# A change to a kernel

A Trainium2 kernel in raw Bass. Each change is traced through the code before it is run; then its result is given, and at the end why.

## The inputs

From the reference program:

~~~python
kernel_name = 'mk_gnn_resnorm_d4_gnn_r16_982e66'
~~~

The reference program's inputs, by name, type and shape:

~~~text
x: float32 [3125, 128]
src: int32 [103125]
dst: int32 [103125]
edge_type_3: int32 [103125]
L0_gnn_W: float32 [3, 128, 128]
L0_gnn_a_src: float32 [3, 128]
L0_gnn_a_dst: float32 [3, 128]
L0_gnn_b: float32 [3, 128]
L1_gnn_g_in: float32 [128]
L1_gnn_be_in: float32 [128]
L1_gnn_w1: float32 [128, 256]
L1_gnn_b1: float32 [256]
L1_gnn_g1: float32 [256]
L1_gnn_be1: float32 [256]
L1_gnn_w2: float32 [256, 128]
L1_gnn_b2: float32 [128]
L1_gnn_g2: float32 [128]
L1_gnn_be2: float32 [128]
L2_gnn_W: float32 [3, 128, 128]
L2_gnn_att_src: float32 [3, 4, 32]
L2_gnn_att_dst: float32 [3, 4, 32]
L2_gnn_bias: float32 [3, 128]
L2_gnn_rel_w: float32 [3]
L3_gnn_wq: float32 [128, 128]
L3_gnn_bq: float32 [128]
L3_gnn_wk: float32 [128, 128]
L3_gnn_bk: float32 [128]
L3_gnn_wv: float32 [128, 128]
L3_gnn_bv: float32 [128]
L3_gnn_wo: float32 [128, 128]
L3_gnn_bo: float32 [128]
L3_gnn_w1: float32 [128, 512]
L3_gnn_b1: float32 [512]
L3_gnn_w2: float32 [512, 128]
L3_gnn_b2: float32 [128]
L3_gnn_g1: float32 [128]
L3_gnn_be1: float32 [128]
L3_gnn_g2: float32 [128]
L3_gnn_be2: float32 [128]
~~~

## The kernel

This version passes the check below. Parts that the changes do not touch are left out, as marked.

~~~python
from contextlib import ExitStack
import concourse.bass as bass
from concourse import mybir
F32 = mybir.dt.float32
F16 = mybir.dt.float16
BF16 = mybir.dt.bfloat16
I32 = mybir.dt.int32
U32 = mybir.dt.uint32
ALU = mybir.AluOpType
ACT = mybir.ActivationFunctionType
AX = mybir.AxisListType
N = 3125
P = 125
NB = N // P
D = 128
PAD = 128
ROWS = 128
E = 103125
CH = P
NCH = E // CH
R = 3
DG = 5
# ... lines 23 to 25 left out
SUB = 25
# ... lines 27 to 29 left out
STAGES = 3
EPS = 1e-5
ROUND = 12582912.0
class Chain:
    def __init__(self, eng, sem, base=0):
        self.eng, self.sem, self.n, self.base = eng, sem, 0, base
# ... lines 36 to 47 left out
def prepare(nc, K, S):
# ... lines 49 to 51 left out
    with ExitStack() as ctx:
        sb = lambda name, shape, dt: ctx.enter_context(nc.sbuf_tensor(name, shape, dt))
# ... lines 54 to 57 left out
        top = sb("subtop", [P, NCH // SUB], F32)
# ... lines 59 to 67 left out
        rows = sb("rows_of", [P, DG], U32)
# ... lines 69 to 85 left out
        with nc.Block() as block:
# ... lines 87 to 224 left out
            def _(pe):
                pe.wait_ge(own, 1)
                for c in range(NCH // SUB):
                    pe.wait_ge(compared, c + 1)
                    for n, (c0, c1) in enumerate(((0, CUT), (CUT, P))):
                        ins = pe.matmul(K.ps[0:P, 5 + n, 0:(c1 - c0) * DG], ones[:], above[:, c, c0 * DG:c1 * DG],
                                        start=(c == 0), stop=(c == NCH // SUB - 1))
                        if c == NCH // SUB - 1:
                            ins.then_inc(counted, 1)
                pe.wait_ge(made, 3)
                pe.wait_ge(consts, 80)
                for k in range(6):
                    pe.transpose(K.ps[:, k // 3, (k % 3) * D:(k % 3 + 1) * D], K.wext[:, k, 0:D],
                                 K.ident[:]).then_inc(wturned, 1)
                pe.wait_ge(filled, 27)
# ... lines 240 to 243 left out
                for j in range(DG):
                    for w in range(WIN):
                        for k in range(2):
                            n = 2 * w + k
                            pe.transpose(K.ps[0:P, j, n * P:(n + 1) * P], win[:, j, w, :, k],
                                         K.ident[0:P, 0:P]).then_inc(turned, 1)
@phase
def count_edges(nc, K, S):
    OHS = 5
# ... lines 253 to 255 left out
    ADDED = (3, 8, 13, 18, 23)
    with ExitStack() as ctx:
        sb = lambda name, shape, dt: ctx.enter_context(nc.sbuf_tensor(name, shape, dt))
        lo1 = sb("lo1", [P, P // DG, PAD, WIN], BF16)
# ... lines 260 to 268 stand in the diff
                with pool.Fori(0, NB) as i:
                    pool.wait_ge(moved, 5 * i + 7)
                    for own in [stage[0:P, bass.ds(i % STAGES, 1), r, bass.ds(i, 1), 0:P] for r in range(R)] + \
                            [total[0:P, bass.ds(i % 2, 1), bass.ds(i, 1), 0:P]]:
                        own = own.rearrange("p a h d -> p (a h) d")
                        pool.tensor_tensor(own, own, K.ident16[0:P, 0:P].unsqueeze(1), ALU.add).then_inc(diag, 1)
            @block.vector
            def _(v):
                wide = v.value_load(K.wide[0:1, 0:1], min_val=0, max_val=1)
                with v.If(wide < 1):
                    with v.Fori(0, NB) as i:
                        for b in range(P // DG):
                            v.wait_ge(counted, i * (P // DG) + b + 1)
# ... lines 282 to 290 left out
                            ins.then_inc(hot, 1)
                with v.Else():
                    with v.Fori(0, NG // OHS) as i:
                        for s in range(OHS):
                            with v.Fori(0, STEPS) as c:
                                v.wait_ge(wide_used, i * (OHS * STEPS) + s * STEPS + c + 1)
                                base = K.group_base[:, bass.ds(i * OHS + s, 1)]
                                for w in range(SLOTS):
                                    v.tensor_scalar(lo_wide[:, w], K.iota_col[:, 0:PAD],
                                                    K.keys[:, bass.ds(c * SLOTS + w, 1), 0], None, ALU.is_equal)
                                    ins = v.tensor_scalar(col1[:, w], K.iota_col[:], base,
# ... lines 302 to 307 stand in the diff
                pe.sem_inc(moved, 1)
                def add_up(i, n, own=True):
                    slot, q = (i % STAGES, n - 1) if own else ((i + STAGES - 1) % STAGES, 4)
                    pe.wait_ge(taken, i * (P // DG) + 5 * n + OHS)
                    pe.wait_ge(moved, 5 * i + n + 1)
                    for half, (h0, h1) in enumerate(HALVES):
                        for r in range(R):
                            ins = pe.matmul(K.ps[0:P, OHS + half, 0:(h1 - h0) * NB], K.ident16[0:P, 0:P],
                                            stage[0:P, bass.ds(slot, 1), r, h0:h1, bass.ds(25 * q, 25)]
                                            .rearrange("p a h d -> p (a h) d"), start=(r == 0), stop=(r == R - 1))
                    ins.then_inc(summed, 1)
                wide = pe.value_load(K.wide[0:1, 0:1], min_val=0, max_val=1)
                with pe.If(wide < 1):
                    with pe.Fori(0, NB) as i:
                        for b in range(P // DG):
                            s = b % OHS
                            pe.wait_ge(hot, i * (P // DG) + b + 1)
                            pe.wait_ge(taken, i * (P // DG) + b + 1)
# ... lines 326 to 328 left out
                            ins.then_inc(counted, 1)
                            if b in ADDED:
                                add_up(i, ADDED.index(b), own=(b != ADDED[0]))
                with pe.Else():
                    pe.sem_inc(wide_used, 1)
                    def five_groups(i):
                        for s in range(OHS):
                            pe.wait_ge(taken, i * OHS + s + 1)
                            pe.matmul(K.ps[:, s, :], K.zeros[0:P, 0:128], K.zeros[0:P], start=True, stop=True)
                            with pe.Fori(0, STEPS) as c:
                                pe.wait_ge(wide_hot, i * (OHS * STEPS) + s * STEPS + c + 1)
# ... lines 340 to 342 left out
                                ins.then_inc(wide_used, 1)
                            pe.matmul(K.ps[:, s, 0:128], K.zeros[0:P, 0:128], K.zeros[0:P, 0:128], start=False, stop=False,
                                      skip_group_check=True).then_inc(counted, 1)
                    with pe.Fori(0, NB) as i:
                        add_up(i, 0, own=False)
                        with pe.Fori(0, 4) as q:
                            five_groups(i * 5 + q)
# ... lines 350 to 355 stand in the diff
                def move_total(i, n):
                    act.wait_ge(summed, 5 * i + n + 1)
                    if n == 1:
                        act.wait_ge(stored, 64 * i + 64 * (STAGES - 1))
                    slot, q = (i % 2, n - 1) if n else ((i + 1) % 2, 4)
                    for half, (h0, h1) in enumerate(HALVES):
                        ins = act.activation(total[0:P, bass.ds(slot, 1), h0:h1, 25 * q:25 * q + 25]
# ... lines 363 to 365 left out
                    ins.then_inc(moved, 1)
                with act.Fori(0, NB) as i:
                    act.wait_ge(stored, 64 * i + 64)
                    for b in range(P // DG):
                        act.wait_ge(counted, i * (P // DG) + b + 1 + OHS)
                        dst = stage[0:P, bass.ds(i % STAGES, 1), :, :, DG * b:DG * (b + 1)]
                        act.activation(dst.rearrange("p a r h d -> p (a r h) d"),
                                       K.ps[0:P, b % OHS, 0:GW].rearrange("p (x d) -> p x d", d=DG),
                                       ACT.Copy).then_inc(taken, 1)
# ... lines 375 to 380 stand in the diff
                with sp.Fori(0, NB) as i:
                    sp.wait_ge(diag, 4 * i + 4)
                    sp.wait_ge(stored, 64 * i + 64 * STAGES)
                    for r in range(R):
                        sp.dma_start(K.counts[r, :, bass.ds(i, 1)].rearrange("p a h d -> p (a h d)"),
# ... lines 386 to 392 stand in the diff
    with nc.Block() as block:
        @block.tensor
        def _(pe):
            for k in range(NB):
                pe.transpose(K.ps[:, k // 4, (k % 4) * P:(k % 4 + 1) * P], src[0:P, k, 0:D],
                             K.ident[0:P, 0:P]).then_inc(turned, 1)
        def move(eng, bank):
            eng.wait_ge(turned, min(4 * bank + 4, NB))
            w = min(4 * P, N - 4 * P * bank)
            out, got = dst[:, 4 * P * bank:4 * P * bank + w], K.ps[:, bank, 0:w]
            return out, got
        @block.vector
        def _(v):
            for bank in range(0, 7, 2):
                out, got = move(v, bank)
                v.tensor_copy(out, got)
        @block.scalar
        def _(act):
            for bank in range(1, 7, 2):
                out, got = move(act, bank)
                act.activation(out, got, ACT.Copy)
@phase
def batch_norm(nc, K, S, tag, z, out, g=None, b=None, relu=False, rows=None, bias=None):
    with ExitStack() as ctx:
        sb = lambda name, shape, dt: ctx.enter_context(nc.sbuf_tensor(tag + name, shape, dt))
        st = sb("st", [D, 7, 6], F32)
        mv = sb("mv", [D, 2], F32)
        sc = sb("sc", [D, 2], F32)
        own, rstd, turned, filled_v, filled_a = (S(tag + "_" + n) for n in
                                                 ("own", "rstd", "turned", "filledv", "filleda"))
        with nc.Block() as block:
            def bank(eng, m):
# ... lines 425 to 434 left out
            def _(v):
# ... lines 436 to 455 left out
                half = 1700
# ... lines 457 to 460 left out
            def _(act):
# ... lines 462 to 468 left out
                act.activation(out[:, 1700:N], z[:, 1700:N], ACT.Relu if relu else ACT.Identity,
                               bias=sc[:, 1:2], scale=sc[:, 0:1])
@phase
def rows_norm(nc, K, S, tag, x, cols=None, dst=None, store=None):
    PIECES = ((0, 12), (12, 20), (20, NB))
    by_act = lambda k: k < 16 or k == 24
    with ExitStack() as ctx:
        sb = lambda name, shape, dt: ctx.enter_context(nc.sbuf_tensor(tag + name, shape, dt))
        st = sb("st", [P, NB, 6], F32)
        mv = sb("mv", [P, NB, 2], F32)
        shift = sb("shift", [P, NB], F32)
        summed, own, known, rstd, scaled, by_a, by_v, turned, stored = (S(tag + "_" + n) for n in (
# ... lines 481 to 484 left out
        with nc.Block() as block:
# ... lines 486 to 503 left out
            def _(v):
                link = Chain(v, own)
                def statistics(p):
                    k0, k1 = PIECES[p]
                    for k in range(k0, k1):
                        if cols is not None:
                            v.wait_ge(summed, min(k // 4 * 4 + 4, NB))
                        ins = v.bn_stats(st[:, k], read(k))
                    link(ins)
                    for k in range(k0, k1):
                        ins = v.bn_aggr(mv[:, k], st[:, k])
                    link(ins)
                    v.tensor_scalar(mv[:, k0:k1, 1], mv[:, k0:k1, 1], EPS, None, ALU.add).then_inc(known, 1)
                def scale(p):
# ... lines 518 to 537 left out
            def _(act):
                for p, (k0, k1) in enumerate(PIECES):
# ... lines 540 to 542 left out
                    for k in range(k0, k1):
                        if by_act(k):
                            act.activation(x[:, k], read(k), ACT.Identity, bias=shift[:, k:k + 1],
                                           scale=mv[:, k, 1:2]).then_inc(by_a, 1)
# ... lines 547 to 551 left out
            if store is not None:
                @block.sync
                def _(sp):
                    rows = store.rearrange("(b p) f -> p b f", p=P)
# ... lines 556 to 561 left out
class Scores:
    def __init__(self, sb, S, H, F, hx, rooms):
        self.H, self.F, self.W, self.sign, self.hx = H, F, D + 2 * H, 1.0 if H == 1 else -1.0, hx
# ... lines 565 to 574 left out
        self.top = sb("top", [P, 1], F32)
        self.thr = sb("thr", [P, 2, NB, H], F32)
# ... lines 577 to 603 left out
    def factors(self, v, link):
        H, F, FH, hx, u, val, thr, gmax = self.H, self.F, D // self.H, self.hx, self.u, self.val, self.thr, self.gmax
# ... lines 606 to 632 left out
    def values(self, v, q):
# ... lines 634 to 639 left out
        v.tensor_scalar(val[:, :, :, 1, FH:FH + 1], self.u[:, 0, s].unsqueeze(3), self.sign * TOP, None, ALU.mult
# ... lines 641 to 643 left out
                               ALU.mult).then_inc(self.vals_ready, 1)
    def low(self, v, q):
        s = slice(5 * q, 5 * q + 5)
        v.wait_ge(self.part, q + 1)
# ... lines 648 to 671 stand in the diff
            else:
                eng.wait_ge(used, 25 * g + 50)
# ... lines 674 to 684 stand in the diff
                    first = sp.snap(5 * g)
                    ready_first(sp, first)
                    for c in range(5):
                        sp.wait_ge(used, 25 * g + 5 * c + 5)
                        sp.dma_start(ct[:, c], counts[:, bass.ds(first, 5), 5 * c:5 * c + 5]).then_inc(landed[c], 16)
            @block.scalar
            def _(act):
# ... lines 692 to 705 stand in the diff
                    act.wait_ge(Q.adp, m + 1)
                    act.activation(ad[:, 4 * m:4 * m + n, 0:P], K.ps[0:P, m, 0:n * P].rearrange("p (b c) -> p b c", c=P),
# ... lines 708 to 714 stand in the diff
                    step(0, s)
                    if s in HIGH_AFTER:
                        Q.high(act, HIGH_AFTER[s])
                for s in range(AHEAD):
                    step(1, s)
                for b in range(5):
                    drain(0, b)
# ... lines 722 to 738 stand in the diff
                v.sem_inc(drained, 5)
                v.sem_inc(below, 5)
                def products(g, s):
# ... lines 742 to 748 stand in the diff
                    v.tensor_tensor(sel[:, s % 5, 1], ct[0:P, s // 5, :, s % 5], sel[:, s % 5, 0], ALU.subtract
                                    ).then_inc(masked, 1)
                def step(g, s):
                    products(g, s)
                    rest(*((g, s - 1) if s else (g - 1, NB - 1)))
                def drain(g, b):
                    sums_complete(v, g, b)
                    v.wait_ge(half, 5 * g + b + 1)
# ... lines 757 to 770 stand in the diff
                    if s in VALUES_AFTER:
                        Q.values(v, VALUES_AFTER[s])
                    if s in LOW_AFTER:
                        Q.low(v, LOW_AFTER[s])
                for s in range(AHEAD):
                    step(1, s)
# ... lines 777 to 804 stand in the diff
                for m in range(7):
                    w = min(500, N - 500 * m)
                    pe.wait_ge(Q.projv, (NB - 1 - m) // 7 * 7 + m + 1)
# ... lines 808 to 815 stand in the diff
                                pe.wait_ge(Q.ready, s // 5 + 1)
                        pe.wait_ge(masked, 25 * g + s + 1)
                        for b in range(5):
                            if s == 0:
                                if first:
                                    pe.wait_ge(Q.adt, b + 1)
                                pe.wait_ge(drained, 5 * g + b + 1)
                                pe.matmul(K.ps[:, b, 0:2 * F], K.zeros[0:P, 0:128], K.zeros[0:P, 0:2 * F], start=True,
                                          stop=True)
                            for a in range(2):
                                for p in range(2):
                                    ins = pe.matmul(K.ps[:, b, a * F:(a + 1) * F], sel[:, s % 5, a, b],
                                                    Q.mv[:, s, (2 * p + a) * F:(2 * p + a + 1) * F],
                                                    start=False, stop=False, skip_group_check=True)
                            if s == NB - 1 and b < 4:
                                ins.then_inc(full, 1)
                        ins.then_inc(used, 1)
# ... lines 833 to 838 stand in the diff
    HF = H * F
    VALUES_AFTER, LOW_AFTER = {3: 2, 8: 3, 13: 4}, {2: 1, 6: 2, 11: 3, 16: 4}
    HIGH_AFTER = {4: 2, 9: 3, 14: 4}
    by_act = lambda s: list(range(2 if s % 8 == 7 else 1, H))
    masks = [sum(len(by_act(i)) for i in range(s)) for s in range(NB + 1)]
    with ExitStack() as ctx:
        sb = lambda name, shape, dt: ctx.enter_context(nc.sbuf_tensor(tag + name, shape, dt))
        hx = sb("hx", [P, NB, D + 8], F32)
        num = hx[:].rearrange("p b f -> p (b f)")[:, 0:NB * HF].rearrange("p (b h f) -> p b h f", b=NB, h=H)
        Q = Scores(sb, lambda n: S(tag + "_" + n), H, F, hx, 2)
        ct = sb("ct", [ROWS, 5, 5, 5, PAD], F16)
        ad = sb("ad", [P, 2, H, 5 * PAD], F32)
        sel = sb("sel", [P, 5, H, 5, PAD], F16)
        spread = K.ps[0:P].rearrange("p (h k) f -> p h (k f)", h=H)[:, :, 0:5 * PAD].rearrange("p h (b d) -> p h b d", d=PAD)
        ROUNDS = [(5 + 4 * m, 5 + m % 3) for m in range(5)]
        adr = ad[0:H, 1].rearrange("p h d -> p (h d)")[:, 0:20 * PAD].rearrange("p (b d) -> p b d", d=PAD)
        msk = sb("msk", [P, 5, 3, 5, PAD], F16)
        tmp = sb("tmp", [P, 2, 2 * HF], F32)
        rden = sb("rden", [P, NB, 4], F32)
        landed = [S(f"{tag}_landed{c}") for c in range(5)]
        (padded, adst, ad_landed, masked, used, full, scaled, drained, mready, turns) = (
            S(tag + "_" + n) for n in ("padded", "adst", "ad_landed", "masked", "used", "full", "scaled", "drained",
                                       "mready", "turns"))
        with nc.Block() as block:
# ... lines 863 to 869 stand in the diff
            def _(sp):
                for c in range(5):
                    sp.dma_start(ct[:, c], counts[:, 0:5, 5 * c:5 * c + 5]).then_inc(landed[c], 16)
                sp.wait_ge(padded, 1)
# ... lines 874 to 876 left out
                with sp.Fori(1, 5) as g:
                    slot, first = sp.snap(g % 2), sp.snap(5 * g)
                    made, had = sp.snap(25 * g + 1), sp.snap(16 * g)
                    ready_first(sp, slot, first, made, had)
                    sp.wait_ge(used, made)
# ... lines 882 to 885 left out
                    for c in range(5):
                        sp.wait_ge(used, 25 * g + 5 * c + 5)
                        sp.dma_start(ct[:, c], counts[:, bass.ds(first, 5), 5 * c:5 * c + 5]).then_inc(landed[c], 16)
            @block.scalar
            def _(act):
                act.sem_inc(ad_landed, 16)
                def step(g, s):
# ... lines 893 to 901 stand in the diff
                    act.wait_ge(Q.adp, h + 1)
                    act.activation(ad[:, 0, h].rearrange("p (b d) -> p b d", d=PAD)[:, :, 0:P], spread[:, h, :, 0:P],
                                   ACT.Copy).then_inc(Q.adt, 1)
# ... lines 905 to 911 stand in the diff
                    if s in HIGH_AFTER:
                        Q.high(act, HIGH_AFTER[s])
                    if s < 5:
                        b0, bank = ROUNDS[s]
                        act.wait_ge(Q.adp, 5 + s)
                        act.activation(adr[:, b0 - 5:b0 - 1, 0:P], K.ps[0:H, bank, 0:500].rearrange("p (b c) -> p b c", c=P),
                                       ACT.Copy).then_inc(Q.adt, 1)
# ... lines 919 to 923 left out
            def _(v):
                link = Chain(v, Q.own)
                v.sem_inc(drained, 5)
                v.sem_inc(masked, 5)
                wr = K.relw[0:P, 3 + r:4 + r]
                def step(g, s):
                    n, c = len(by_act(s)), ct[0:P, s // 5, :, s % 5]
                    v.wait_ge(ad_landed, 16 * g + 16)
                    v.wait_ge(landed[s // 5], 16 * g + 16)
# ... lines 933 to 943 stand in the diff
                    for p in range(2):
                        if p == 1:
                            v.wait_ge(Q.ready, 3 * q + 1)
# ... lines 947 to 949 left out
                def drain(g):
                    for b in range(6):
                        if b < 4:
                            v.wait_ge(full, 4 * g + b + 1)
                        elif b == 4:
                            v.wait_ge(used, 25 * g + 50)
                        if b < 5:
                            v.tensor_tensor(tmp[:, b % 2].rearrange("p (x f) -> p x f", f=F),
                                            K.ps[0:P, b, 0:2 * HF].rearrange("p (x f) -> p x f", f=F),
                                            Q.c[:, bass.ds(5 * g + b, 1)].rearrange("p b h a -> p (b h a)").unsqueeze(2)
                                            .to_broadcast([P, 2 * H, F]), ALU.mult).then_inc(drained, 1)
                        if b > 0:
                            v.wait_ge(drained, 5 * g + b + 5)
# ... lines 963 to 966 left out
                if r == 0:
                    bias = K.rows[0:P, 0:D]
                    link(v.tensor_scalar(bias, bias, wr, None, ALU.mult))
                    for i in range(1, R):
                        link(v.scalar_tensor_tensor(bias, K.rows[0:P, i * D:(i + 1) * D], K.relw[0:P, 3 + i:4 + i], bias,
                                                    ALU.mult, ALU.add))
                    link(v.tensor_tensor(K.x[:], K.x[:], bias.unsqueeze(1).to_broadcast([P, NB, D]), ALU.add))
                Q.factors(v, link)
                Q.values(v, 0)
# ... lines 976 to 982 stand in the diff
                    if s in VALUES_AFTER:
                        Q.values(v, VALUES_AFTER[s])
                    if s in LOW_AFTER:
# ... lines 986 to 1007 left out
            def _(pe):
# ... lines 1009 to 1014 left out
                def addend_rows(m):
                    b0, bank = ROUNDS[m]
# ... lines 1017 to 1088 left out
def gather_rows(nc, K, S, tag, ct, parts, span, rows, terms=None):
    made, taken, used, full, drained = (S(tag + "_" + n) for n in ("made", "taken", "used", "full", "drained"))
    landed = [S(f"{tag}_landed{c}") for c in range(5)]
    with ExitStack() as ctx:
        sb = lambda name, shape, dt: ctx.enter_context(nc.sbuf_tensor(name, shape, dt))
        Q = Split(sb, S, tag, rows, parts, span)
        with nc.Block() as block:
# ... lines 1096 to 1145 left out
            def _(v):
                link = Chain(v, Q.own)
                v.sem_inc(drained, 5)
                if terms is None:
                    for bank in range(7):
                        b0, b1 = 4 * bank, min(4 * bank + 4, NB)
# ... lines 1152 to 1180 left out
def attend_to_keys(nc, K, S, tag, ct, parts, span, qkv, att):
# ... lines 1182 to 1186 left out
    with ExitStack() as ctx:
        sb = lambda name, shape, dt: ctx.enter_context(nc.sbuf_tensor(tag + name, shape, dt))
# ... lines 1189 to 1194 left out
        (turned, moved, used, drained, cleared, own, mult, red, centred, exped, turns) = (S(tag + "_" + n) for n in (
            "turned", "moved", "used", "drained", "cleared", "own", "mult", "red", "centred", "exped", "turns"))
        made, taken, unit = (S(tag + "_" + n) for n in ("made", "taken", "unit"))
        landed = [S(f"{tag}_landed{g}") for g in range(5)]
        Q = Split(sb, S, tag + "q", qkv[:, :, D:2 * D], parts, span)
        T16 = K.ps[:].bitcast(F16)
        with nc.Block() as block:
# ... lines 1202 to 1278 left out
            def _(v):
# ... lines 1280 to 1283 left out
                bias = K.rows[0:P, ROW_QKV:NROW]
# ... lines 1285 to 1342 left out
def linear_columns(nc, K, S, tag, outs):
# ... lines 1344 to 1346 left out
    with nc.Block() as block:
# ... lines 1348 to 1359 left out
        def _(act):
            for n, ((dst, terms, bias, func, add), m) in enumerate(steps):
                if on_act[n]:
                    w = min(500, N - 500 * m)
                    act.wait_ge(done, n + 1)
                    act.activation(dst[:, 500 * m:500 * m + w], K.ps[:, n % 8, 0:w], func or ACT.Identity,
                                   bias=bias).then_inc(taken_a, 1)
# ... lines 1367 to 1378 left out
STEEP = 1.0e8
# ... lines 1380 to 1383 left out
COL, NCOL = {}, 0
# ... lines 1385 to 1388 left out
ROW_QKV = 3 * D + 3
NROW = ROW_QKV + 3 * D
class Names:
    pass
def build(nc, args, out):
    K = Names()
    K.src_in, K.dst_in, K.typ_in = (args[n] for n in ("src", "dst", "typ"))
    K.x_in, K.w_in, K.cols_in, K.rows_in = (args[n] for n in ("x_in", "w_in", "cols_in", "rows_in"))
    K.w1_in, K.w2_in, K.wq_in, K.wk_in = (args[n] for n in ("w1_in", "w2_in", "wq_in", "wk_in"))
    K.wv_in, K.wo_in, K.fw1_in, K.fw2_in = (args[n] for n in ("wv_in", "wo_in", "fw1_in", "fw2_in"))
    with ExitStack() as ctx:
        sb = lambda name, shape, dt: ctx.enter_context(nc.sbuf_tensor(name, shape, dt))
        S = lambda name: ctx.enter_context(nc.semaphore(name))
        col = lambda name, i=0: K.cols[:, COL[name] + i:COL[name] + i + 1]
        K.ps = ctx.enter_context(nc.psum_tensor("ps", [128, 8, 512], F32))
        K.counts = nc.dram_tensor("counts", [R, ROWS, NB, NB, PAD], F16)
        K.counts_all = nc.dram_tensor("counts_all", [ROWS, NB, NB, PAD], F16)
        K.edge_keys = nc.dram_tensor("edge_keys", [2 * E], F32)
        K.ad_rows = nc.dram_tensor("ad_rows", [4, NB, PAD], F32)
        K.x = sb("x", [P, NB, D], F32)
        K.zT = sb("zT", [D, N], F32)
        K.wext = sb("wext", [D, 6, D + 8], F32)
        K.cols = sb("cols", [D, NCOL], F32)
        K.rows = sb("rows", [128, NROW], F32)
        K.relw = sb("relw", [128, 6], F32)
        K.w1 = sb("w1", [D, 2, D], F32)
        K.w2 = sb("w2", [D, 2, D], F32)
        K.wqkv = sb("wqkv", [D, 3 * D], F32)
        K.wo = sb("wo", [D, D], F32)
        K.fw1 = sb("fw1", [D, 4, D], F32)
        K.fw2 = sb("fw2", [D, 4, D], F32)
        K.ident = sb("ident", [128, 128], F32)
        K.ident16 = sb("ident16", [128, 128], F16)
# ... lines 1422 to 1427 stand in the diff
                K.keys = sb2("keys", [P, NCH, 2], F32)
                K.group_base = sb2("group_base", [P, NG], F32)
                K.iota_col = sb2("iota_col", [P, GE], F16)
                K.iota_pair = sb2("iota_pair", [P, PAD, WIN], F16)
# ... lines 1432 to 1447 stand in the diff
            sb2 = lambda name, shape, dt: c2.enter_context(nc.sbuf_tensor(name, shape, dt))
            z = sb2("z1", [P, NB, D], F32)
            parts = sb2("parts1", [P, NB, 2, D], F16)
            span = sb2("span1", [P, 1], F32)
            ct = sb2("ct1", [ROWS, 5, 5, 5, PAD], F16)
            wide = sb2("wide1", [D, 2, N], F32)
            w1, w2 = K.w1, K.w2
            batch_norm(nc, K, "b1", K.zT, K.zT, col("g_in"), col("be_in"))
# ... lines 1456 to 1468 left out
        with ExitStack() as c2:
            sb2 = lambda name, shape, dt: c2.enter_context(nc.sbuf_tensor(name, shape, dt))
            att = sb2("att3", [P, NB, D], F32)
            with ExitStack() as c3:
                sb3 = lambda name, shape, dt: c3.enter_context(nc.sbuf_tensor(name, shape, dt))
# ... lines 1474 to 1476 left out
                ct = sb3("ct3", [ROWS, 5, 5, 5, PAD], F16)
                attend_to_keys(nc, K, "c3", ct, parts, span[:], qkv, att)
            with ExitStack() as c3:
                sb3 = lambda name, shape, dt: c3.enter_context(nc.sbuf_tensor(name, shape, dt))
# ... lines 1481 to 1523 left out
~~~

## The check

Each version is built for the chip and then run in the instruction-level simulator with its race detector on. The run must end, and the outputs must be finite and agree with the reference within bounds. A version can fail by a data race, a semaphore race, a deadlock, NaN or inf, wrong values, a read of memory that it has not written, or a refusal by the build. The simulator fills memory that was never written with NaN and refuses most reads of bytes that still belong to an earlier tile. The race detector takes semaphore waits and drains, with what follows from them, as order. Queue order serves between TensorE's matmuls and transposes, except in the row-tile case below; on another engine it does not order a compute instruction's write after an earlier compute instruction's read, whatever the distance. It also counts as data races, when nothing orders them, two engines on one PSUM bank and 32-partition quadrant, reads included; two matmuls from different row tiles of one tiling mode into one bank and quadrant; and two Pool instructions in which different Q7 cores both read or both write the same 16 partitions, the cores being counted from each operand's start partition. A wait on an engine's compute instruction covers its earlier compute instructions. Most reads of SBUF or PSUM bytes last written under another tensor's name are refused, padding included.

## Change 1, to the kernel above

~~~diff
--- before.py
+++ after.py
@@ -260,9 +260,14 @@
         col1 = sb("col1", [P, SLOTS, GE], BF16)
         stage, total = K.stage, K.total
         lo_wide = lo1[:].rearrange("p s l w -> p (s l w)")[:, 0:SLOTS * PAD].rearrange("p (s l) -> p s l", l=PAD)
-        (hot, counted, taken, summed, stored, diag, wide_hot, wide_used, moved) = (
-            S("count_" + n) for n in ("hot", "counted", "taken", "summed", "stored", "diag",
-                                      "wide_hot", "wide_used", "moved"))
+        (hot, counted, taken, summed, diag, wide_hot, wide_used, moved, turned) = (
+            S("count_" + n) for n in ("hot", "counted", "taken", "summed", "diag",
+                                      "wide_hot", "wide_used", "moved", "turned"))
+        stored = K.stored
+        def columns_of(eng, bank):
+            eng.wait_ge(turned, min(4 * bank + 4, NB))
+            w = min(4 * P, N - 4 * P * bank)
+            return K.zT[:, 4 * P * bank:4 * P * bank + w], K.ps[:, bank, 0:w]
         with nc.Block() as block:
             @block.gpsimd
             def _(pool):
@@ -302,6 +307,8 @@
                                                           K.keys[:, bass.ds(c * SLOTS + w, 1), 1],
                                                           ALU.add, ALU.is_equal)
                                 ins.then_inc(wide_hot, 1)
+                for bank in range(0, 7, 2):
+                    v.tensor_copy(*columns_of(v, bank))
             @block.tensor
             def _(pe):
                 pe.sem_inc(counted, OHS)
@@ -350,6 +357,11 @@
                             add_up(i, q + 1)
                         five_groups(i * 5 + 4)
                 add_up(NB, 0, own=False)
+                for n in range(NB):
+                    if n == 4 * OHS:
+                        pe.wait_ge(moved, 5 * NB + 2)
+                    pe.transpose(K.ps[:, n // 4, (n % 4) * P:(n % 4 + 1) * P], K.x[:, n], K.ident[0:P, 0:P]
+                                 ).then_inc(turned, 1)
             @block.scalar
             def _(act):
                 act.sem_inc(taken, OHS)
@@ -375,6 +387,8 @@
                         if b - 1 in ADDED:
                             move_total(i, ADDED.index(b - 1))
                 move_total(NB, 0)
+                for bank in range(1, 7, 2):
+                    act.activation(*columns_of(act, bank), ACT.Copy)
             @block.sync
             def _(sp):
                 sp.sem_inc(stored, 64 * STAGES)
@@ -386,7 +400,6 @@
                                      stage[:, bass.ds(i % STAGES, 1), r].rearrange("p a h d -> p (a h d)")).then_inc(stored, 16)
                     sp.dma_start(K.counts_all[:, bass.ds(i, 1)].rearrange("p a h d -> p (a h d)"),
                                  total[:, bass.ds(i % 2, 1)].rearrange("p a h d -> p (a h d)")).then_inc(stored, 16)
-                sp.wait_ge(stored, 64 * NB + 64 * STAGES)
 @phase
 def turn_to_columns(nc, K, S, tag, src, dst):
     turned = S(tag + "_turned")
@@ -648,24 +661,36 @@
         v.tensor_tensor(self.parts[:, s, :, 1], self.val[:, q % self.rooms].rearrange("p b h a f -> p b h (a f)"),
                         self.parts[:, s, :, 0], ALU.subtract).then_inc(self.ready, 1)
 @phase
-def layer_one(nc, K, S, tag, k, counts, z, degree=False):
+def layer_one(nc, K, S, tag, k, counts, bias, degree=False, behind_stores=False):
     F, AHEAD = D + 2, 3
     VALUES_AFTER, LOW_AFTER = {1: 2, 5: 3, 10: 4}, {3: 1, 8: 2, 13: 3, 18: 4}
     HIGH_AFTER = {1: 1, 4: 2, 9: 3, 14: 4}
+    TURNED_AT, FILLED_AT, STATS_AT, HALF = 8, 12, 16, 1700
     with ExitStack() as ctx:
         sb = lambda name, shape, dt: ctx.enter_context(nc.sbuf_tensor(tag + name, shape, dt))
         hx = sb("hx", [P, NB, D + 8], F32)
         Q = Scores(sb, lambda n: S(tag + "_" + n), 1, F, hx, 5)
-        ad = sb("ad", [P, NB, PAD], F32)
-        ct = sb("ct", [ROWS, 5, 5, 5, PAD], F16)
-        num = sb("num", [P, NB, F], F32)
-        rden = sb("rden", [P, NB], F32)
+        ad = sb("ad", [P, NB, P], F32)
+        if behind_stores:
+            room = K.stage[:].rearrange("p a r h d -> p (a r h d)")
+            ct = room[:, 0:125 * PAD].rearrange("p (c b s d) -> p c b s d", c=5, b=5, s=5)
+            sel = room[0:P, 125 * PAD:175 * PAD].rearrange("p (s a b d) -> p s a b d", s=5, a=2, b=5)
+            tmp = room[0:P, 175 * PAD:175 * PAD + 10 * F].bitcast(F32).rearrange("p (b f) -> p b f", f=F)
+        else:
+            ct = sb("ct", [ROWS, 5, 5, 5, PAD], F16)
+            sel = sb("sel", [P, 5, 2, 5, PAD], F16)
+            tmp = sb("tmp", [P, 5, F], F32)
+        num = sb("num", [P, 5, F], F32)
+        rden = sb("rden", [P, 5], F32)
+        z = sb("z", [P, 5, D], F32)
+        st = sb("st", [D, 10, 6], F32)
+        bmv = sb("bmv", [D, 2], F32)
+        sc = sb("sc", [D, 2], F32)
         msk = sb("msk", [P, 5, 5, PAD], F16)
-        sel = sb("sel", [P, 5, 2, 5, PAD], F16)
-        tmp = sb("tmp", [P, 5, F], F32)
         landed = [S(f"{tag}_landed{c}") for c in range(5)]
-        (padded, mready, turns, below, masked, used, full, half, drained, root) = (S(tag + "_" + n) for n in (
-            "padded", "mready", "turns", "below", "masked", "used", "full", "half", "drained", "root"))
+        (padded, mready, turns, below, masked, used, full, half, drained, root, divided, normed, turned, filled, rstd) = (
+            S(tag + "_" + n) for n in ("padded", "mready", "turns", "below", "masked", "used", "full", "half", "drained",
+                                       "root", "divided", "normed", "turned", "filled", "rstd"))
         def sums_complete(eng, g, b):
             if b < 4:
                 eng.wait_ge(full, 4 * g + b + 1)
@@ -674,11 +699,13 @@
         with nc.Block() as block:
             @block.gpsimd
             def _(pool):
-                pool.memset(ad[:, :, P:PAD], 0.0).then_inc(padded, 1)
+                pool.memset(msk[:, :, :, P:PAD], 0.0).then_inc(padded, 1)
                 pool.wait_ge(Q.mx, 2)
                 pool.partition_all_reduce(Q.gmax[:, 1], Q.gmax[:, 0], P, bass.bass_isa.ReduceOp.max).then_inc(Q.mxr, 1)
             @block.sync
             def _(sp):
+                if behind_stores:
+                    sp.wait_ge(K.stored, 64 * NB + 64 * STAGES)
                 for c in range(5):
                     sp.dma_start(ct[:, c], counts[:, 0:5, 5 * c:5 * c + 5]).then_inc(landed[c], 16)
                 with sp.Fori(1, 5) as g:
@@ -692,14 +719,20 @@
                 def step(g, s):
                     act.wait_ge(below, 25 * g + s + 1)
                     act.sem_inc(turns, 1)
-                    act.activation(msk[:, s % 5], ad[:, bass.ds(5 * g, 5)], ACT.Sigmoid, bias=Q.thr[:, 1, s, 0:1],
-                                   scale=-STEEP).then_inc(mready, 1)
+                    act.activation(msk[:, s % 5, :, 0:P], ad[:, bass.ds(5 * g, 5), 0:P], ACT.Relu,
+                                   bias=Q.thr[:, 1, s, 0:1], scale=-STEEP).then_inc(mready, 1)
                 def drain(g, b):
                     sums_complete(act, g, b)
                     act.wait_ge(drained, 5 * g + b + 1)
                     act.sem_inc(turns, 1)
                     act.activation(tmp[:, b], K.ps[0:P, b, 0:F], ACT.Copy,
                                    scale=Q.c[:, bass.ds(5 * g + b, 1), 0, 0]).then_inc(half, 1)
+                act.sem_inc(filled, 1)
+                def fill(g):
+                    act.wait_ge(turned, g + 2)
+                    act.activation(K.zT[:, bass.ds(625 * g, 500)], K.ps[:, 5, 0:500], ACT.Identity, bias=bias)
+                    act.activation(K.zT[:, bass.ds(625 * g + 500, 125)], K.ps[:, 6, 0:P], ACT.Identity, bias=bias
+                                   ).then_inc(filled, 1)
                 Q.move_and_exp(act, K)
                 for m in range(7):
                     n = min(4, NB - 4 * m)
@@ -708,7 +741,6 @@
                                    ACT.Copy).then_inc(Q.adt, 1)
                 Q.high(act, 0)
                 Q.exp_of_addends(act)
-                act.wait_ge(padded, 1)
                 act.wait_ge(Q.adt, 7)
                 act.wait_ge(Q.ur, 3)
                 for s in range(NB):
@@ -722,17 +754,27 @@
                 with act.Fori(1, 4) as g:
                     for s in range(AHEAD, NB):
                         step(g, s)
+                        if s == FILLED_AT:
+                            fill(g - 1)
                     for s in range(AHEAD):
                         step(g + 1, s)
                     for b in range(5):
                         drain(g, b)
                 for s in range(AHEAD, NB):
                     step(4, s)
+                    if s == FILLED_AT:
+                        fill(3)
                 for b in range(5):
                     drain(4, b)
                 if degree:
                     act.wait_ge(root, 1)
                     act.activation(K.dinv[:], K.dinv[:], ACT.Sqrt).then_inc(root, 1)
+                fill(4)
+                act.wait_ge(rstd, 1)
+                act.activation(bmv[:, 1:2], bmv[:, 1:2], ACT.Sqrt).then_inc(rstd, 1)
+                act.wait_ge(filled, 6)
+                act.wait_ge(rstd, 3)
+                act.activation(K.zT[:, HALF:N], K.zT[:, HALF:N], ACT.Relu, bias=sc[:, 1:2], scale=sc[:, 0:1])
             @block.vector
             def _(v):
                 link = Chain(v, Q.own)
@@ -742,7 +784,7 @@
                     v.wait_ge(used, 25 * g + s + 21)
                     v.wait_ge(landed[s // 5], 16 * g + 16)
                     v.wait_ge(mready, 25 * g + s + 1)
-                    v.tensor_tensor(sel[:, s % 5, 0], msk[:, s % 5], ct[0:P, s // 5, :, s % 5], ALU.mult
+                    v.tensor_tensor(sel[:, s % 5, 0], msk[:, s % 5], ct[0:P, s // 5, :, s % 5], ALU.min
                                     ).then_inc(below, 1)
                 def rest(g, s):
                     v.wait_ge(below, 25 * g + s + 6)
@@ -757,14 +799,28 @@
                     if degree:
                         v.tensor_copy(K.dinv[:, bass.ds(5 * g + b, 1)], K.ps[0:P, b, F - 1:F])
                         v.tensor_copy(K.dinv2[:, bass.ds(5 * g + b, 1)], K.ps[0:P, b, 2 * F - 1:2 * F])
-                    v.scalar_tensor_tensor(num[:, bass.ds(5 * g + b, 1)].rearrange("p a f -> p (a f)"),
-                                           K.ps[0:P, b, F:2 * F], Q.c[:, bass.ds(5 * g + b, 1), 0, 1], tmp[:, b],
-                                           ALU.mult, ALU.add).then_inc(drained, 1)
+                    v.scalar_tensor_tensor(num[:, b], K.ps[0:P, b, F:2 * F], Q.c[:, bass.ds(5 * g + b, 1), 0, 1],
+                                           tmp[:, b], ALU.mult, ALU.add).then_inc(drained, 1)
+                def divide(g):
+                    v.wait_ge(drained, 5 * g + 10)
+                    v.reciprocal(rden[:], num[:, :, D]).then_inc(divided, 1)
+                    v.wait_ge(divided, 2 * g + 1)
+                    v.tensor_scalar(rden[:], rden[:], Q.top[:], None, ALU.mult).then_inc(divided, 1)
+                    v.wait_ge(divided, 2 * g + 2)
+                    v.wait_ge(turned, g + 1)
+                    v.tensor_tensor(z[:], num[:, :, 0:D], rden[:].unsqueeze(2).to_broadcast([P, 5, D]), ALU.mult
+                                    ).then_inc(normed, 1)
+                def statistics(g):
+                    v.wait_ge(filled, g + 2)
+                    v.bn_stats(st[:, bass.ds(2 * g, 1)].rearrange("p a x -> p (a x)"), K.zT[:, bass.ds(625 * g, 500)])
+                    return v.bn_stats(st[:, bass.ds(2 * g + 1, 1)].rearrange("p a x -> p (a x)"),
+                                      K.zT[:, bass.ds(625 * g + 500, 125)])
                 Q.factors(v, link)
                 Q.values(v, 0)
                 Q.addends(v, link)
                 Q.values(v, 1)
                 Q.low(v, 0)
+                v.wait_ge(padded, 1)
                 products(0, 0)
                 for s in range(1, NB):
                     step(0, s)
@@ -777,28 +833,39 @@
                 v.wait_ge(Q.ur, 3)
                 for b in range(5):
                     drain(0, b)
+                divide(0)
                 with v.Fori(1, 4) as g:
                     for s in range(AHEAD, NB):
                         step(g, s)
+                        if s == STATS_AT:
+                            statistics(g - 1)
                     for s in range(AHEAD):
                         step(g + 1, s)
                     for b in range(5):
                         drain(g, b)
+                    divide(g)
                 for s in range(AHEAD, NB):
                     step(4, s)
+                    if s == STATS_AT:
+                        statistics(3)
                 rest(4, NB - 1)
                 for b in range(5):
                     drain(4, b)
-                v.wait_ge(drained, 30)
+                divide(4)
                 if degree:
                     link(v.tensor_tensor(K.dinv[:], K.dinv[:], K.dinv2[:], ALU.add))
                     v.tensor_scalar(K.dinv[:], K.dinv[:], 1.0, None, ALU.max).then_inc(root, 1)
-                link(v.reciprocal(rden[:], num[:, :, D]))
-                link(v.tensor_scalar(rden[:], rden[:], Q.top[:], None, ALU.mult))
-                v.tensor_tensor(z[0:P], num[:, :, 0:D], rden[:].unsqueeze(2).to_broadcast([P, NB, D]), ALU.mult)
-                if degree:
                     v.wait_ge(root, 2)
                     v.reciprocal(K.dinv[:], K.dinv[:])
+                link(statistics(4))
+                link(v.bn_aggr(bmv[:], st[:].rearrange("p a b -> p (a b)")))
+                v.tensor_scalar(bmv[:, 1:2], bmv[:, 1:2], EPS, None, ALU.add).then_inc(rstd, 1)
+                v.wait_ge(rstd, 2)
+                link(v.reciprocal(sc[:, 0:1], bmv[:, 1:2]))
+                v.scalar_tensor_tensor(sc[:, 1:2], bmv[:, 0:1], -1.0, sc[:, 0:1], ALU.mult, ALU.mult).then_inc(rstd, 1)
+                v.wait_ge(rstd, 3)
+                link(v.tensor_scalar(K.zT[:, 0:HALF], K.zT[:, 0:HALF], sc[:, 0:1], sc[:, 1:2], ALU.mult, ALU.add))
+                v.tensor_scalar(K.zT[:, 0:HALF], K.zT[:, 0:HALF], 0.0, None, ALU.max)
             @block.tensor
             def _(pe):
                 Q.project(pe, K, k)
@@ -808,8 +875,17 @@
                     pe.matmul(K.ps[0:P, m, 0:w], K.wext[:, k, D + 1:D + 2].to_broadcast([D, P]),
                               K.zT[:, 500 * m:500 * m + w], start=True, stop=True).then_inc(Q.adp, 1)
                 pe.sem_inc(used, 25)
+                pe.sem_inc(turned, 1)
+                def turn_back(g):
+                    pe.wait_ge(normed, g + 1)
+                    pe.wait_ge(filled, g + 1)
+                    for b in range(5):
+                        ins = pe.transpose(K.ps[:, 5 + b // 4, b % 4 * P:b % 4 * P + P], z[:, b], K.ident[0:P, 0:P])
+                    ins.then_inc(turned, 1)
                 def turn(g, first):
                     for s in range(NB):
+                        if s == TURNED_AT and not first:
+                            turn_back(g - 1)
                         if s % 5 == 0:
                             pe.wait_ge(landed[s // 5], 16 * g + 16)
                             if first:
@@ -833,6 +909,7 @@
                 turn(0, True)
                 with pe.Fori(1, 5) as g:
                     turn(g, False)
+                turn_back(4)
 @phase
 def layer_heads(nc, K, S, tag, k, counts, r):
     H, F, AHEAD = 4, 33, 3
@@ -863,7 +940,8 @@
             @block.gpsimd
             def _(pool):
                 pool.memset(adr[:, :, P:PAD], 0.0).then_inc(padded, 1)
-                pool.memset(ad[:, 0].rearrange("p h (b d) -> p (h b) d", d=PAD)[:, :, P:PAD], 0.0).then_inc(padded, 1)
+                pool.memset(sel[:, :, 0:2, :, P:PAD], 0.0).then_inc(padded, 1)
+                pool.memset(msk[:, :, :, :, P:PAD], 0.0).then_inc(padded, 1)
                 pool.wait_ge(Q.mx, 2)
                 pool.partition_all_reduce(Q.gmax[:, 1], Q.gmax[:, 0], P, bass.bass_isa.ReduceOp.max).then_inc(Q.mxr, 1)
             @block.sync
@@ -893,9 +971,9 @@
                     act.wait_ge(masked, 25 * g + s + 1)
                     act.sem_inc(turns, 1)
                     for n, h in enumerate(by_act(s)):
-                        act.activation(msk[:, s % 5, n], ad[:, bass.ds(g % 2, 1), h]
-                                       .rearrange("p a (b d) -> p (a b) d", d=PAD),
-                                       ACT.Sigmoid, bias=Q.thr[:, 1, s, h:h + 1],
+                        act.activation(msk[:, s % 5, n, :, 0:P], ad[:, bass.ds(g % 2, 1), h]
+                                       .rearrange("p a (b d) -> p (a b) d", d=PAD)[:, :, 0:P],
+                                       ACT.Relu, bias=Q.thr[:, 1, s, h:h + 1],
                                        scale=-STEEP).then_inc(mready, 1)
                 Q.move_and_exp(act, K)
                 for h in range(H):
@@ -905,7 +983,6 @@
                 Q.high(act, 0)
                 Q.exp_of_addends(act)
                 Q.high(act, 1)
-                act.wait_ge(padded, 2)
                 act.wait_ge(Q.adt, 4)
                 for s in range(NB):
                     step(0, s)
@@ -933,11 +1010,12 @@
                     v.wait_ge(used, 25 * g + s + 21)
                     for h in range(H - n):
                         v.scalar_tensor_tensor(
-                            sel[:, s % 5, h], ad[:, bass.ds(g % 2, 1), h].rearrange("p a (b d) -> p (a b) d", d=PAD),
-                            Q.thr[:, 0, s, h:h + 1], c, ALU.is_lt, ALU.mult)
+                            sel[:, s % 5, h, :, 0:P],
+                            ad[:, bass.ds(g % 2, 1), h].rearrange("p a (b d) -> p (a b) d", d=PAD)[:, :, 0:P],
+                            Q.thr[:, 0, s, h:h + 1], c[:, :, 0:P], ALU.is_lt, ALU.mult)
                     v.wait_ge(mready, masks[NB] * g + masks[s + 1])
                     v.tensor_tensor(sel[:, s % 5, H - n:H], msk[:, s % 5, 0:n],
-                                    c.unsqueeze(1).to_broadcast([P, n, 5, PAD]), ALU.mult).then_inc(masked, 1)
+                                    c.unsqueeze(1).to_broadcast([P, n, 5, PAD]), ALU.min).then_inc(masked, 1)
                 def low(q):
                     s = slice(5 * q, 5 * q + 5)
                     Q.low(v, q)
@@ -976,7 +1054,7 @@
                 Q.addends(v, link)
                 Q.values(v, 1)
                 low(0)
-                v.wait_ge(padded, 2)
+                v.wait_ge(padded, 3)
                 v.wait_ge(Q.adt, 4)
                 for s in range(NB):
                     step(0, s)
@@ -1422,6 +1500,10 @@
         K.zeros = sb("zeros", [ROWS, 512], BF16)
         K.dinv = sb("dinv", [P, NB], F32)
         K.dinv2 = sb("dinv2", [P, NB], F32)
+        K.stored = S("stored")
+        c0 = ctx.enter_context(ExitStack())
+        K.stage = c0.enter_context(nc.sbuf_tensor("stage", [ROWS, STAGES, R, NB, PAD], F16))
+        K.total = c0.enter_context(nc.sbuf_tensor("total", [ROWS, 2, NB, PAD], F16))
         with nc.cleanup_on_exit():
             with ExitStack() as c2:
                 sb2 = lambda name, shape, dt: c2.enter_context(nc.sbuf_tensor(name, shape, dt))
@@ -1432,16 +1514,13 @@
                 K.window_lo = sb2("window_lo", [P, NG, WIN], F16)
                 K.window_col = sb2("window_col", [P, NG, WIN], F32)
                 K.wide = sb2("wide", [1, 1], I32)
-                K.stage = sb2("stage", [ROWS, STAGES, R, NB, PAD], F16)
-                K.total = sb2("total", [ROWS, 2, NB, PAD], F16)
                 prepare(nc, K)
                 count_edges(nc, K)
-        turn_to_columns(nc, K, "t0", K.x, K.zT)
         for l in range(3):
             tag = f"g{l}"
-            with nc.cleanup_on_exit(), nc.sbuf_tensor(tag + "z", [P, NB, D], F32) as z:
-                layer_one(nc, K, tag, l, K.counts_all, z, degree=(l == 0))
-                batch_norm(nc, K, tag + "b", K.zT, K.zT, relu=True, rows=z, bias=col("b0", l))
+            with nc.cleanup_on_exit():
+                layer_one(nc, K, tag, l, K.counts_all, col("b0", l), degree=(l == 0), behind_stores=(l == 0))
+            c0.close()
         with nc.cleanup_on_exit():
             rows_norm(nc, K, "ln0", K.x, cols=K.zT, dst=K.zT)
         with nc.cleanup_on_exit(), ExitStack() as c2:
~~~

### Trace

1. Hunks in order.
- count_edges names: `stored` becomes `K.stored`; `turned` and `columns_of` are new.
- count_edges vector: copies banks 0, 2, 4, 6 into `K.zT`.
- count_edges tensor: 25 transposes of `K.x` into banks 0 to 6.
- count_edges scalar: copies banks 1, 3, 5. count_edges sync: the final `stored` wait goes.
- layer_one head: `ad` is [P,NB,P]; with `behind_stores`, `ct`, `sel` and `tmp` are views of `K.stage`; `num`, `rden`, `z` cover five blocks; `st`, `bmv`, `sc` and five semaphores are new.
- layer_one pool and sync: memset of the `msk` padding; a `K.stored` wait.
- layer_one scalar: Relu mask, `fill`, final Sqrt and Relu.
- layer_one vector: `ALU.min`, `divide`, `statistics`, normalisation.
- layer_one tensor: `turn_back` into banks 5 and 6.
- layer_heads: pad memsets of `sel` and `msk`, Relu and min, `padded` 3.
- build: `c0` holds `stage` and `total`; `turn_to_columns` and `batch_norm` calls go.

2. Can the count transposes overwrite banks 0 to 4 still being read? `add_up(NB, 0, own=False)` waits taken >= 625 + 0 + 5 = 630. ACT gives 5 initially and 25*25 = 625, so every bank evacuation is complete. Banks 5 and 6 start at n = 20 behind `pe.wait_ge(moved, 5 * NB + 2)` = 127. The supply is 1 from PE, 125 from the loop and 1 from `move_total(NB, 0)`, exactly 127. Neither a race nor a hang.

3. Consumers: bank 0 waits turned 4, bank 1 waits 8, bank 5 waits 24, bank 6 waits min(28, 25) = 25 with w = 3125 - 3000 = 125. PE never returns to a bank once its count is met. VectorE and ScalarE take different banks and different zT columns. The input [125,128] and identity [125,125] give [128,125]. The load of `K.x` and its wait lie in lines left out; the removed phase also had no DMA wait of its own.

4. Is the dropped `stored` wait made up? `stage` and `total` now live in `c0` until after layer 0, so freeing the count tensors does not touch them. In layer 0 SP waits 64*25 + 192 = 1792; supply 192 + 25*64 = 1792. Only then are `ct` loads issued from `counts_all`. VectorE first writes `sel` in products(0,0) after `landed[0]` >= 16, hence after the stores. ACT writes `tmp` after full sums, later still. Nothing else touches the room before.

5. Room sizes: stage row 3*3*25*128 = 28800 fp16. ct 16000, sel to 22400, tmp 10*130 = 1300 more, to 23700. The tmp byte offset 44800 is a multiple of 4, and the fp32 view has 650 = 5*130 elements. One tensor name covers these bytes.

6. Space in layer 0: stage and total 70400 bytes; base tensors about 42000; hx 13600, ad 12500, num 2600, z 2560, msk 6400, small ones about 300; Scores' parts and five-room values about 52000 by inference, as those lines are left out. This is about 200 KB against about 212,800 usable bytes, roughly 10 KB spare.

7. Semaphores of the new pipeline. divide(g) waits drained 5g+10: initial 5 plus 5(g+1). g=0: 10; g=2: 20; g=4: 30. `divided` waits 1,2 then 5,6 then 9,10, two increments each trip. z is rewritten after turned g+1, where turned is 1 plus turn_back calls 0..g-1, so PE has read z. turn_back(g) needs normed g+1 and filled g+1: filled is 1 plus fills 0..g-1. fill(g) needs turned g+2. statistics(g) needs filled g+2. At g=4: filled 5 before turn_back, 6 after.

8. Could this cycle? In turn(g), turn_back(g-1) sits before s=8. ACT blocks on fill(g-1) after step 12, when VectorE can still reach products 12 and rest 11, so PE gets masked through s=7 and passes. VectorE needs fill only after step 16, and divide(g-1) precedes step (g,3). No cycle. fill(4) follows the Sqrt whose `root` comes after divide(4), which waits turned 5 from turn_back(3), already inside turn(4). That ends too.

9. VectorE writes after its own reads: drain(g+1,b) rewrites `num` read by divide(g)'s tensor_tensor. Queue order does not help. The drain waits for sums through `full`, which PE raises at s=24, after turn_back(g) waited normed g+1. That orders `num`, and `rden` likewise.

10. Banks 5 and 6 before turn_back(0): ACT's addend reads precede its mask steps; a wait on mready covers them and masked carries that to PE. Later writes wait filled. The Trainium skill's PSUM page forbids two engines in one bank and quadrant; here ACT's reads of 5 and 6 are bracketed by turned and filled while matmuls use 0 to 4. Columns: 4*125 = 500, and the fifth goes to bank 6.

11. zT: fill(0) overwrites columns PE used for projection, but turned 2 comes later on PE. Columns run 0..624, 625..1249, 1250..1874, 1875..2499, 2500..3124, the whole 3125. bn_stats over 500 and 125 fills st rows 0..9; `link(statistics(4))` covers all earlier ones. rstd goes 1 (VectorE), 2 (ACT), 3 (VectorE), each behind the previous. Final writes split at 1700, after filled 6 and the linked statistics.

12. Padding: layer_one `msk` columns 125..127 are zeroed and VectorE waits padded 1; min with a count pad gives 0, so sel is wholly written. In heads, by_act has 3 or 2 entries, so the scalar_tensor_tensor covers head 0, or 0 and 1; `sel[:, :, 0:2, :, P:PAD]` covers both. Three memsets meet `padded, 3`. The memset patterns have four free dims at most, and the head and block dims merge.

13. Mask value: Relu(thr - 1e8*ad) in fp16 exceeds 65504 once the gap passes about 6.6e-4, so `msk` may hold inf. Does it spread? Its only printed use is `ALU.min` with a finite count, which returns the count. No subtraction or product meets it; sel's second half is ct - sel. Values inside (0, count) occur only for gaps near 1e-8 times the count, where the two slopes of the leaky function meet, so either factor fits. Whether the simulator rejects an intermediate inf is not shown; the Trainium skill does not say how fp16 overflow is written.

14. Weighing: counts, banks and reuse agree. The remaining doubts are the fp16 overflow of the mask and unseen lines (K.x load, cleanup). The riskiest new access is `ct`, `sel` and `tmp` inside `K.stage` while stores may be running; `sp.wait_ge(K.stored, 64 * NB + 64 * STAGES)` closes it. The forecast is a pass, with inf on the way as the main alternative.

Verdict before the run: it passes the check (chance of passing: 71 in 100).

### Result

The version produced NaN or inf.

~~~text
NonfiniteError: g0msk has 38888 nonfinite elements, 48.61%
~~~

## Trying a fix

Step 13 found it: `g0msk` is layer 0's F16 `msk`, and 38888 elements (48.61%, so of 80000, one `[P, 5, PAD]` slot) overflow under `ACT.Relu` with `scale=-STEEP`. The repair needs fp32's exponent range in the same two bytes, also for `msk` in `layer_heads`.

~~~diff
--- before.py
+++ after.py
@@ -687,5 +687,5 @@
         bmv = sb("bmv", [D, 2], F32)
         sc = sb("sc", [D, 2], F32)
-        msk = sb("msk", [P, 5, 5, PAD], F16)
+        msk = sb("msk", [P, 5, 5, PAD], BF16)
         landed = [S(f"{tag}_landed{c}") for c in range(5)]
         (padded, mready, turns, below, masked, used, full, half, drained, root, divided, normed, turned, filled, rstd) = (
@@ -930,5 +930,5 @@
         ROUNDS = [(5 + 4 * m, 5 + m % 3) for m in range(5)]
         adr = ad[0:H, 1].rearrange("p h d -> p (h d)")[:, 0:20 * PAD].rearrange("p (b d) -> p b d", d=PAD)
-        msk = sb("msk", [P, 5, 3, 5, PAD], F16)
+        msk = sb("msk", [P, 5, 3, 5, PAD], BF16)
         tmp = sb("tmp", [P, 2, 2 * HF], F32)
         rden = sb("rden", [P, NB, 4], F32)
~~~

BF16 holds 1e8 times any ordinary gap, so the mask stays finite. `ALU.min` then takes a BF16 and an F16 input and writes F16 counts; coarser rounding matters only for masks inside (0, count). No tensor grows and no wait changes. The remaining risk is a later fault that the early stop hid: the views of `K.stage`, the `K.stored` wait or the new pipeline of `fill` and `divide`. A pass is likely. Chance of passing: 84 in 100.

The patched version passed the check.

The run confirms that a BF16 `msk` holds the scaled differences and that the rest of change 1 passes; the patched version was not run on a chip. The patch cures the overflow and leaves the check as it was. It adds no wait, takes back no part of the change and gives up mantissa bits in the mask. No run tested the `layer_heads` line alone, so its need is read from the code.

## Why change 1 failed

The deciding rule comes from the stated check and the result together: a nonfinite intermediate can fail the version, even where the outputs would come out finite. Before the change `ACT.Sigmoid` kept the mask within 0 to 1, so F16 was wide enough, and `ALU.mult` needed no more. By arithmetic, inf against a finite count under min still selects the count, so harm on a chip is open, not run.

The trace in hindsight. Step 13 reached the cause and then let it go. It tested only whether the inf spreads and left the checker's attitude as "not shown". The stated check asks for finite outputs and separately lists "NaN or inf" as a failure, without limiting it to outputs, so an intermediate inf had to be counted as a likely failure.

The step also kept the overflow at "may". With a factor of 1e8, a finite result needs every positive difference to stay below about 6.55e-4, while `bias=Q.thr[:, 1, s, 0:1]` and `ad` carry data-dependent scores. Overflow was very likely, and step 14 should have ranked it first, not as "the main alternative". Step 13 also did not follow the same Relu into the F16 `msk` of `layer_heads`, which the patched version mends too.

The counts of steps 2, 4, 5 and 7 stand on recounting.

To carry over. When a bounded activation such as Sigmoid is replaced by Relu with a large scale, compare the scaled range with the output dtype's largest finite value. Where the check counts nonfinite intermediates, a later `min` that absorbs the inf does not close the question.
